# A change to a kernel

A Trainium2 kernel in Tile. Each change is traced through the code before it is run; then its result is given, and at the end why.

## The inputs

From the reference program:

~~~python
kernel_name = 'mk_xattn_ffn_d2_seqx_r4_e822e7'
~~~

The reference program's inputs, by name, type and shape:

~~~text
x: float32 [16, 512, 256]
ctx_1024: float32 [16, 64, 256]
mask_SxS2_bk0: bool [512, 64]
mask_BxS2_bk1: bool [16, 64]
L0_xattn_Wq: float32 [256, 256]
L0_xattn_bq: float32 [256]
L0_xattn_Wk: float32 [256, 256]
L0_xattn_bk: float32 [256]
L0_xattn_Wv: float32 [256, 256]
L0_xattn_bv: float32 [256]
L0_xattn_Wo: float32 [256, 256]
L0_xattn_bo: float32 [256]
L0_ffn_Wr: float32 [256, 8]
L0_ffn_br: float32 [8]
L0_ffn_W_up: float32 [4, 256, 682]
L0_ffn_b_up: float32 [4, 682]
L0_ffn_W_down: float32 [8, 682, 256]
L0_ffn_b_down: float32 [8, 256]
L1_xattn_wq: float32 [256, 256]
L1_xattn_bq: float32 [256]
L1_xattn_wk: float32 [256, 256]
L1_xattn_bk: float32 [256]
L1_xattn_wv: float32 [256, 256]
L1_xattn_bv: float32 [256]
L1_xattn_wo: float32 [256, 256]
L1_xattn_bo: float32 [256]
L1_ffn_Wg: float32 [8, 256, 256]
L1_ffn_Wu: float32 [8, 256, 256]
L1_ffn_Wd: float32 [8, 256, 256]
L1_ffn_Wr: float32 [256, 8]
L1_ffn_temperature: float32 [1]
~~~

## The kernel

This version passes the check below.

~~~python
import math
from contextlib import ExitStack
import numpy as np
import concourse.bass as bass
import concourse.tile as tile
from concourse import mybir
from concourse.masks import make_identity
from concourse._compat import with_exitstack
F32 = mybir.dt.float32
F32R = mybir.dt.float32r
F16 = mybir.dt.float16
BF16 = mybir.dt.bfloat16
I32 = mybir.dt.int32
U8 = mybir.dt.uint8
AF = mybir.ActivationFunctionType
ALU = mybir.AluOpType
AX = mybir.AxisListType
PSUM = bass.MemoryType.PSUM
DRAM = bass.MemoryType.DRAM
P = 128
B, S, D = 16, 512, 256
SK = 64
H, HD = 16, 16
NP = H // 2
VW = 2 * HD + 2
NT = B * S
NJ = S // P
NC = D // P
NE = 8
CAP = NT // NE
F0 = 682
FC = 114
FCH = [(i * FC, min(FC, F0 - i * FC)) for i in range((F0 + FC - 1) // FC)]
NF = len(FCH)
FLAST = FCH[-1][1]
ROW = D + NE
I1 = 256
EPS = 1e-5
NEG = -100000000.0
BIG = 1e30
KR = 96
KM = 4
ESH = 15 * math.log(2.0)
GOLDEN_CENTER = 1.0 / math.e
GOLDEN_LOWER = 0.5 - math.log(4.0 / 3.0)
GOLDEN_UPPER = 0.5
def bc(ap, axis, shape):
    return ap.unsqueeze(axis).to_broadcast(shape)
@with_exitstack
def xattn_moe_kernel(ctx: ExitStack, tc: tile.TileContext, a: dict, out: bass.AP):
    nc = tc.nc
    const = ctx.enter_context(tc.tile_pool(name="const", bufs=1))
    dram = ctx.enter_context(tc.tile_pool(name="dram", bufs=1, space=DRAM))
    x1_d = dram.tile([NT, D], F32, name="x1_d")
    h1_d = dram.tile([NT, ROW], F32, name="h1_d")
    w1_d = dram.tile([NE, P, 3 * 2 * NC * I1], F32, name="w1_d")
    k_d = [dram.tile([2, D, B * SK], F32, name=f"k_d{n}") for n in range(2)]
    nm_d = [dram.tile([B, 32, S], F32, name=f"nm_d{n}") for n in range(2)]
    ident = const.tile([P, P], F32, name="ident")
    make_identity(nc, ident)
    esh = const.tile([P, 1], F32, name="esh")
    nc.gpsimd.memset(esh, ESH)
    neg = const.tile([P, 1], F32, name="neg")
    nc.gpsimd.memset(neg, NEG)
    ones2 = const.tile([32, 2, SK], F32, name="ones2")
    nc.gpsimd.memset(ones2, 1.0)
    nc.gpsimd.affine_select(
        out=ones2, in_=ones2, pattern=[[-2, 2], [0, SK]], compare_op=ALU.is_ge,
        fill=0.0, base=0, channel_multiplier=1,
    )
    nc.gpsimd.affine_select(
        out=ones2, in_=ones2, pattern=[[2, 2], [0, SK]], compare_op=ALU.is_ge,
        fill=0.0, base=1, channel_multiplier=-1,
    )
    ksts, vbds = [], []
    for i in range(2):
        k = const.tile([P, NP, 2 * SK], F32R, name=f"kst{i}")
        nc.vector.memset(k.bitcast(F32), 0.0)
        nc.vector.tensor_copy(
            k[KR:P], bc(ones2.rearrange("r i k -> r (i k)"), 1, [32, NP, 2 * SK])
        )
        ksts.append(k)
        v = const.tile([P, NP, 3, VW], BF16, name=f"vbd{i}")
        nc.vector.memset(v, 0.0)
        nc.vector.memset(v[0:64, :, 0, HD : HD + 1], 1.0)
        nc.vector.memset(v[64:128, :, 0, VW - 1 : VW], 1.0)
        vbds.append(v)
    lay = {}
    def layer(n, pool):
        w = {}
        for k in "qo":
            for s in "hl":
                w[k + s] = pool.tile([P, NC, D], F32R, name=f"w{k}{s}{n}")
        w["v3"] = pool.tile([P, B // 2, 3, D], BF16, name=f"v3{n}")
        w["bq"] = pool.tile([P, NC], F32, name=f"bq{n}")
        w["bo"] = pool.tile([P, D], F32, name=f"bo{n}")
        lay[n] = w
    def products(ps, pairs):
        last = len(pairs) - 1
        for i, ((lh, ll), (rh, rl)) in enumerate(pairs):
            nc.tensor.matmul(ps, lhsT=lh, rhs=rl, start=(i == 0), stop=False)
            nc.tensor.matmul(ps, lhsT=ll, rhs=rh, start=False, stop=False)
            nc.tensor.matmul(ps, lhsT=lh, rhs=rh, start=False, stop=(i == last))
    def layernorm(wk, x, h, act):
        st = wk.tile([P, NJ, 6], F32, tag="ln_st", name="ln_st")
        mv = wk.tile([P, NJ, 2], F32, tag="ln_mv", name="ln_mv")
        ve = wk.tile([P, NJ], F32, tag="ln_ve", name="ln_ve")
        rs = wk.tile([P, NJ], F32, tag="ln_rs", name="ln_rs")
        t = wk.tile([P, NJ], F32, tag="ln_t", name="ln_t")
        for j in range(NJ):
            nc.vector.bn_stats(st[:, j, :], x[:, j, :])
        for j in range(NJ):
            nc.vector.bn_aggr(mv[:, j, :], st[:, j, :])
        v = nc.vector
        v.tensor_scalar(ve, mv[:, :, 1], EPS, None, ALU.add)
        v.tensor_scalar(
            rs.bitcast(I32), ve.bitcast(I32), -0.5, float(0x5F3759DF), ALU.mult, ALU.add
        )
        for _ in range(3):
            v.scalar_tensor_tensor(t, rs, -0.5, rs, ALU.mult, ALU.mult)
            v.tensor_tensor(t, t, ve, ALU.mult)
            v.scalar_tensor_tensor(rs, t, 1.5, rs, ALU.add, ALU.mult)
        if act:
            v.scalar_tensor_tensor(t, mv[:, :, 0], -1.0, rs, ALU.mult, ALU.mult)
            for j in range(NJ):
                nc.scalar.activation(
                    h[:, j, :], x[:, j, :], AF.Identity, bias=t[:, j : j + 1], scale=rs[:, j : j + 1]
                )
        else:
            for j in range(NJ):
                nc.vector.tensor_scalar(
                    h[:, j, :], x[:, j, :], mv[:, j, 0:1], rs[:, j : j + 1], ALU.subtract, ALU.mult
                )
    def split_ps(hi, lo, ps):
        nc.scalar.copy(hi, ps)
        nc.vector.tensor_tensor(lo, ps, hi, ALU.subtract)
    def attention(n, b, wk, bank, x, acc, opt):
        w = lay[n]
        kst, vbd = ksts[b % 2], vbds[b % 2]
        for i in range(2):
            for q, s in enumerate((0, 0, 1)):
                r = 32 * q + 16 * i
                nc.sync.dma_start(
                    out=kst[r : r + 16, :, bass.ts(i, SK)].bitcast(F32),
                    in_=k_d[n][s, :, bass.ts(b, SK)].rearrange("(q i d) k -> i d q k", i=2, d=HD)[i],
                )
        h = wk.tile([P, NJ, D], F32, tag="h", name="h")
        layernorm(wk, x, h, opt["act"])
        nc.gpsimd.tensor_tensor(acc, x, bc(w["bo"], 1, [P, NJ, D]), ALU.add)
        yield
        hT = [wk.tile([P, NC, S], F32R, tag=f"hT{s}", name=f"hT{s}") for s in "hl"]
        for c in range(NC):
            ps = bank("hT")
            for j in range(NJ):
                nc.tensor.transpose(ps[:, bass.ts(j, P)], h[:, j, bass.ts(c, P)], ident)
            split_ps(hT[0][:, c, :], hT[1][:, c, :], ps)
            yield
        q = [wk.tile([P, NC, S], F32R, tag=f"q{s}", name=f"q{s}") for s in "hl"]
        for m in range(NC):
            ps = bank("q")
            products(ps, [
                ((w["qh"][:, c, bass.ts(m, P)], w["ql"][:, c, bass.ts(m, P)]), (hT[0][:, c, :], hT[1][:, c, :]))
                for c in range(NC)
            ])
            bq = w["bq"][:, m : m + 1]
            nc.scalar.activation(q[0][:, m, :], ps, AF.Identity, bias=bq)
            nc.vector.scalar_tensor_tensor(q[1][:, m, :], ps, bq, q[0][:, m, :], ALU.add, ALU.subtract)
            yield
        T = wk.tile([P, NP, S], F32R, tag="T", name="T")
        Tv = T.rearrange("r (m k) t -> r m k t", k=4)
        for i, s in enumerate((0, 1, 0)):
            for k in range(4):
                nc.sync.dma_start(
                    out=Tv[bass.ts(i, 32), :, k, :].bitcast(F32), in_=q[s][bass.ts(k, 32)].bitcast(F32)
                )
        rows = bass.ts(b % 2, SK)
        vsrc = w["v3"][rows, b // 2].rearrange("k t (q i d) -> k i q t d", i=2, d=HD)
        nc.vector.tensor_copy(vbd[0:64, :, :, 0:HD], vsrc[:, 0])
        nc.vector.tensor_copy(vbd[64:128, :, :, HD + 1 : VW - 1], vsrc[:, 1])
        hidden, penT = None, None
        if n == 1:
            hidden, pen = opt["hidden"](wk, b)
            ps = bank("pen")
            for j in range(NJ):
                nc.tensor.transpose(ps[:, bass.ts(j, P)], pen[:, j].rearrange("p i k -> p (i k)"), ident)
            penT = wk.tile([P, S], F32, tag="penT", name="penT")
            nc.scalar.copy(penT, ps)
        yield
        yield
        mx = wk.tile([P, NJ, H], F32, tag="mx", name="mx")
        nm = wk.tile([P, NJ, 2, 2, NP], F32R, tag="nm", name="nm")
        for j in range(NJ):
            for g in range(2):
                sc = bank("sc")
                for k in range(4):
                    p = 4 * g + k
                    nc.tensor.matmul(
                        sc[:, bass.ts(k, P)], lhsT=T[:KR, p, bass.ts(j, P)], rhs=kst[:KR, p, :],
                        start=True, stop=True,
                    )
                scv = sc.rearrange("p (h k) -> p h k", k=SK)
                if n == 1:
                    nc.vector.copy_predicated(
                        scv, bc(hidden[:, j, :], 1, [P, 8, SK]), bc(neg, 2, [P, 8, SK])
                    )
                nc.vector.tensor_reduce(mx[:, j, bass.ts(g, 8)], scv, AX.X, ALU.max)
                yield
        for i in range(2):
            m = mx.rearrange("p j (q i) -> p i j q", i=2)[:, i]
            nc.vector.tensor_scalar(nm[:, :, i, 0, :], m, -1.0, None, ALU.mult)
        for i in range(2):
            m = mx.rearrange("p j (q i) -> p i j q", i=2)[:, i]
            nc.vector.scalar_tensor_tensor(nm[:, :, i, 1, :], m, -1.0, nm[:, :, i, 0, :], ALU.mult, ALU.subtract)
        ps = bank("nm")
        for j in range(NJ):
            nc.tensor.transpose(
                ps[:32, bass.ts(j, P)], nm[:, j].rearrange("p i s q -> p (i s q)").bitcast(F32), ident
            )
        nmT = wk.tile([32, S], F32, tag="nmT", name="nmT")
        nc.scalar.copy(nmT, ps[:32, :])
        nc.sync.dma_start(out=nm_d[n][b], in_=nmT)
        nc.sync.dma_start(
            out=T[KR : KR + KM].bitcast(F32), in_=nm_d[n][b].rearrange("(r q) t -> r q t", q=NP)
        )
        yield
        yield
        yield
        eh = wk.tile([P, NP, S], F16, tag="eh", name="eh")
        el = wk.tile([P, NP, S], F16, tag="el", name="el")
        for p in range(NP):
            ps = bank("sT")
            nc.tensor.matmul(ps, lhsT=kst[: KR + KM, p, :], rhs=T[: KR + KM, p, :], start=True, stop=True)
            e = wk.tile([P, S], F32, tag="e", name="e", bufs=3)
            if n == 1:
                nc.vector.scalar_tensor_tensor(e, ps, 0.0, penT, ALU.min, ALU.add)
                nc.scalar.activation(e, e, AF.Exp, bias=esh)
            else:
                nc.scalar.activation(e, ps, AF.Exp, bias=esh)
            opt["copy_e"](eh[:, p, :], e)
            nc.gpsimd.tensor_tensor(el[:, p, :], e, eh[:, p, :], ALU.subtract)
            yield
        yield
        for jj in range(NJ // 2):
            o = wk.tile([P, 2, D], F32, tag="o", name="o")
            for k in range(2):
                j = 2 * jj + k
                js = bass.ts(j, P)
                ov = o[:, k, :].rearrange("p (h d) -> p h d", d=HD)
                if opt["wide"]:
                    for g in range(2):
                        av = bank("av")[:, : 4 * 3 * VW].rearrange("p (q w) -> p q w", q=4)
                        for i in range(4):
                            p = 4 * g + i
                            vb = vbd[:, p].rearrange("k t w -> k (t w)")
                            nc.tensor.matmul(av[:, i], lhsT=eh[:, p, js], rhs=vb, start=True, stop=False)
                            nc.tensor.matmul(
                                av[:, i, : 2 * VW], lhsT=el[:, p, js], rhs=vb[:, : 2 * VW], start=False, stop=True
                            )
                        avv = av.rearrange("p q (t i d) -> p t q i d", t=3, i=2)
                        rc = wk.tile([P, 8], F32, tag="rc", name="rc")
                        og = ov[:, bass.ts(g, 8), :]
                        og4 = og.rearrange("p (q i) d -> p q i d", i=2)
                        nc.vector.reciprocal(rc.rearrange("p (q i) -> p q i", i=2), avv[:, 0, :, :, HD])
                        nc.vector.tensor_copy(og4, avv[:, 2, :, :, :HD])
                        nc.vector.tensor_tensor(og4, avv[:, 1, :, :, :HD], og4, ALU.add)
                        nc.vector.tensor_tensor(og4, avv[:, 0, :, :, :HD], og4, ALU.add)
                        nc.vector.tensor_tensor(og, og, bc(rc, 2, [P, 8, HD]), ALU.mult)
                        yield
                else:
                    av = bank("av")
                    for p in range(NP):
                        terms = [(eh, 2), (el, 1), (eh, 1), (el, 0), (eh, 0)]
                        for i, (t, v) in enumerate(terms):
                            nc.tensor.matmul(
                                av[:, bass.ts(p, VW)], lhsT=t[:, p, js], rhs=vbd[:, p, v, :],
                                start=(i == 0), stop=(i == len(terms) - 1),
                            )
                    avv = av[:, : H * (HD + 1)].rearrange("p (h d) -> p h d", d=HD + 1)
                    rc = wk.tile([P, H], F32, tag="rc", name="rc")
                    nc.vector.reciprocal(rc, avv[:, :, HD])
                    nc.vector.tensor_tensor(ov, avv[:, :, 0:HD], bc(rc, 2, [P, H, HD]), ALU.mult)
                    yield
            yield
            ps = bank("oT")
            for k in range(2):
                for c in range(NC):
                    nc.tensor.transpose(ps[:, bass.ts(2 * k + c, P)], o[:, k, bass.ts(c, P)], ident)
            oT = [wk.tile([P, 2 * NC, P], F32R, tag=f"oT{s}", name=f"oT{s}") for s in "hl"]
            split_ps(oT[0].rearrange("p a t -> p (a t)"), oT[1].rearrange("p a t -> p (a t)"), ps)
            yield
            ps = bank("o")
            for k in range(2):
                products(ps[:, bass.ts(k, D)], [
                    ((oT[0][:, 2 * k + c, :], oT[1][:, 2 * k + c, :]), (w["oh"][:, c, :], w["ol"][:, c, :]))
                    for c in range(NC)
                ])
            av2 = acc[:, 2 * jj : 2 * jj + 2, :].rearrange("p j d -> p (j d)")
            nc.vector.tensor_tensor(av2, ps, av2, ALU.add)
            yield
    def prepare(n, sp, bank):
        w = lay[n]
        nc.sync.dma_start(out=w["bo"], in_=a[f"bo{n}"].partition_broadcast(P))
        nc.sync.dma_start(out=w["bq"], in_=a[f"bq{n}"])
        nc.vector.tensor_scalar(w["bq"], w["bq"], 0.25, None, ALU.mult)
        bk = sp.tile([P, NC], F32, name=f"bk{n}")
        nc.sync.dma_start(out=bk, in_=a[f"bk{n}"])
        bv = sp.tile([P, D], F32, name=f"bv{n}")
        nc.sync.dma_start(out=bv, in_=a[f"bv{n}"].partition_broadcast(P))
        cx = sp.tile([P, NC, B * SK], F32, tag="big", name="cx")
        nc.sync.dma_start(out=cx, in_=a["ctxT"].rearrange("(c p) k -> p c k", p=P))
        cT = [sp.tile([P, NC, B * SK], F32R, tag=f"cT{s}", name=f"cT{s}") for s in "hl"]
        def load(k, hi, lo, scale=1.0):
            t = sp.tile([P, NC, D], F32, tag="wst", name="wst", bufs=2)
            nc.sync.dma_start(out=t, in_=a[f"W{k}{n}"].rearrange("(c p) m -> p c m", p=P))
            nc.scalar.activation(hi, t, AF.Copy, scale=scale)
            nc.vector.scalar_tensor_tensor(lo, t, scale, hi, ALU.mult, ALU.subtract)
        wk_ = [sp.tile([P, NC, D], F32R, tag=f"wk{s}", name=f"wk{s}") for s in "hl"]
        wv_ = [sp.tile([P, NC, D], F32R, tag=f"wv{s}", name=f"wv{s}") for s in "hl"]
        load("k", *wk_)
        for c in range(NC):
            nc.scalar.copy(cT[0][:, c, :], cx[:, c, :])
            nc.vector.tensor_tensor(cT[1][:, c, :], cx[:, c, :], cT[0][:, c, :], ALU.subtract)
        load("q", w["qh"], w["ql"], 0.25)
        yield
        for m in range(NC):
            for half in range(2):
                cols = bass.ts(half, 512)
                ps = bank("k")
                products(ps, [
                    ((wk_[0][:, c, bass.ts(m, P)], wk_[1][:, c, bass.ts(m, P)]), (cT[0][:, c, cols], cT[1][:, c, cols]))
                    for c in range(NC)
                ])
                kk = [sp.tile([P, 512], F32R, tag=f"kk{s}", name=f"kk{s}", bufs=2) for s in "hl"]
                b1 = bk[:, m : m + 1]
                nc.scalar.activation(kk[0], ps, AF.Identity, bias=b1)
                nc.vector.scalar_tensor_tensor(kk[1], ps, b1, kk[0], ALU.add, ALU.subtract)
                for s in range(2):
                    nc.sync.dma_start(out=k_d[n][s, bass.ts(m, P), cols], in_=kk[s].bitcast(F32))
                yield
        load("v", *wv_)
        load("o", w["oh"], w["ol"])
        yield
        for t in range(B // 2):
            ps = bank("v")
            products(ps[:, :D], [
                ((cT[0][:, c, bass.ts(t, P)], cT[1][:, c, bass.ts(t, P)]), (wv_[0][:, c, :], wv_[1][:, c, :]))
                for c in range(NC)
            ])
            v = sp.tile([P, D], F32, tag="vv", name="vv", bufs=2)
            nc.vector.tensor_tensor(v, ps[:, :D], bv, ALU.add)
            nc.vector.tensor_copy(w["v3"][:, t, 0, :], v)
            nc.gpsimd.tensor_tensor(v, v, w["v3"][:, t, 0, :], ALU.subtract)
            nc.vector.tensor_copy(w["v3"][:, t, 1, :], v)
            nc.gpsimd.tensor_tensor(w["v3"][:, t, 2, :], v, w["v3"][:, t, 1, :], ALU.subtract)
            yield
    def copy_dve(o, i):
        nc.vector.tensor_copy(o, i)
    def copy_act(o, i):
        nc.scalar.copy(o, i)
    hp = ctx.enter_context(tc.tile_pool(name="hp", bufs=1))
    gates = hp.tile([P, NJ, NE, B], F32, name="gates")
    with tc.tile_pool(name="wa1", bufs=1) as w1, tc.tile_pool(name="pa", bufs=8, space=PSUM) as pa:
        stack = ctx.enter_context(ExitStack())
        def bank(name):
            return pa.tile([P, 512], F32, tag="bank", name=name)
        layer(0, w1)
        with tc.tile_pool(name="setup0", bufs=1) as sp:
            for _ in prepare(0, sp, bank):
                pass
        wk = stack.enter_context(tc.tile_pool(name="wa", bufs=2))
        wr0 = w1.tile([P, NC, NE], F32, name="wr0")
        nc.sync.dma_start(out=wr0, in_=a["Wr0"].rearrange("(c p) e -> p c e", p=P))
        br0 = w1.tile([P, NE], F32, name="br0")
        nc.sync.dma_start(out=br0, in_=a["br0"].partition_broadcast(P))
        sh = [P, NJ, NE]
        opt0 = {"act": True, "copy_e": copy_act, "wide": False}
        def block(b):
            x = wk.tile([P, NJ, D], F32, tag="x", name="x")
            nc.sync.dma_start(out=x, in_=a["x"][b].rearrange("(p j) d -> p j d", j=NJ))
            acc = wk.tile([P, NJ, D], F32, tag="acc", name="acc", bufs=4)
            yield from attention(0, b, wk, bank, x, acc, opt0)
            nc.sync.dma_start(out=x1_d[bass.ts(b, S), :].rearrange("(p j) d -> p j d", j=NJ), in_=acc)
            h1 = wk.tile([P, NJ, ROW], F32, tag="h1", name="h1")
            layernorm(wk, acc, h1[:, :, 0:D], True)
            yield
            hT = wk.tile([P, NC, S], F32, tag="h1T", name="h1T", bufs=1)
            for c in range(NC):
                ps = bank("h1T")
                for j in range(NJ):
                    nc.tensor.transpose(ps[:, bass.ts(j, P)], h1[:, j, bass.ts(c, P)], ident)
                nc.scalar.copy(hT[:, c, :], ps)
                yield
            ps = bank("r")
            for j in range(NJ):
                for c in range(NC):
                    nc.tensor.matmul(
                        ps[:, bass.ts(j, NE)], lhsT=hT[:, c, bass.ts(j, P)], rhs=wr0[:, c, :],
                        start=(c == 0), stop=(c == NC - 1),
                    )
            z = wk.tile(sh, F32, tag="z", name="z")
            nc.vector.tensor_tensor(
                z, ps[:, : NJ * NE].rearrange("p (j e) -> p j e", e=NE), bc(br0, 1, sh), ALU.add
            )
            zs = wk.tile([P, NJ], F32, tag="zs", name="zs")
            nc.vector.tensor_reduce(zs, z, AX.X, ALU.max)
            nc.gpsimd.tensor_tensor(z, z, bc(zs, 2, sh), ALU.subtract)
            nc.scalar.activation(z, z, AF.Exp)
            yield
            zr = wk.tile([P, NJ], F32, tag="zr", name="zr")
            nc.vector.tensor_reduce(zr, z, AX.X, ALU.add)
            nc.vector.reciprocal(zr, zr)
            nc.gpsimd.tensor_tensor(h1[:, :, D:ROW], z, bc(zr, 2, sh), ALU.mult)
            nc.gpsimd.tensor_tensor(gates[:, :, :, b], z, bc(zr, 2, sh), ALU.mult)
            nc.sync.dma_start(out=h1_d[bass.ts(b, S), :].rearrange("(p j) d -> p j d", j=NJ), in_=h1)
            yield
        def pipeline(gens, lag):
            active, tick = [], 0
            gens = list(gens)
            while gens or active:
                if gens and tick % lag == 0:
                    active.append(gens.pop(0))
                for g in list(active):
                    if next(g, "end") == "end":
                        active.remove(g)
                tick += 1
        pipeline([block(b) for b in range(B)], 15)
        stack.close()
    layer(1, ctx.enter_context(tc.tile_pool(name="lay1", bufs=1)))
    with tc.tile_pool(name="wb1", bufs=1) as w1, tc.tile_pool(name="wbw", bufs=2) as wp, \
            tc.tile_pool(name="pb", bufs=8, space=PSUM) as pb:
        def bank(name):
            return pb.tile([P, 512], F32, tag="bank", name=name)
        stackb = ctx.enter_context(ExitStack())
        grp = w1.tile([P, 8, 16], F32, name="grp")
        nc.gpsimd.memset(grp, 1.0)
        nc.gpsimd.affine_select(
            out=grp, in_=grp, pattern=[[-16, 8], [0, 16]], compare_op=ALU.is_ge,
            fill=0.0, base=0, channel_multiplier=1,
        )
        nc.gpsimd.affine_select(
            out=grp, in_=grp, pattern=[[16, 8], [0, 16]], compare_op=ALU.is_ge,
            fill=0.0, base=15, channel_multiplier=-1,
        )
        bup = w1.tile([P, NE // 2, NF], F32, name="bup")
        nc.sync.dma_start(out=bup, in_=a["b_up"])
        def split_w(hi, lo, t):
            nc.scalar.copy(hi, t)
            nc.gpsimd.tensor_tensor(lo, t, hi, ALU.subtract)
        def load_up(g):
            w = [wp.tile([P, NC, F0], F32R, tag=f"wup{s}", name=f"wup{s}") for s in "hl"]
            for c in range(NC):
                t = wp.tile([P, F0], F32, tag="wst", name="wst")
                nc.sync.dma_start(out=t, in_=a["W_up"][g, bass.ts(c, P), :])
                split_w(w[0][:, c, :], w[1][:, c, :], t)
            return w
        def load_down(e):
            w = [wp.tile([P, NF, D], F32R, tag=f"wdn{s}", name=f"wdn{s}") for s in "hl"]
            full = (NF - 1) * FC
            t = wp.tile([P, NF, D], F32, tag="wst2", name="wst2", bufs=1)
            nc.sync.dma_start(
                out=t[:FC, : NF - 1, :], in_=a["W_down"][e, :full, :].rearrange("(c p) d -> p c d", p=FC)
            )
            nc.sync.dma_start(out=t[:FLAST, NF - 1, :], in_=a["W_down"][e, full:, :])
            nc.sync.dma_start(out=t[FLAST : FLAST + 1, NF - 1, :], in_=a["b_down"][e : e + 1, :])
            split_w(w[0][:FC, : NF - 1], w[1][:FC, : NF - 1], t[:FC, : NF - 1])
            r = FLAST + 1
            split_w(w[0][:r, NF - 1], w[1][:r, NF - 1], t[:r, NF - 1])
            return w
        wups = {0: load_up(0)}
        wdns = {0: load_down(0)}
        posf = w1.tile([P, NJ, NE, B], F32, name="posf")
        with tc.tile_pool(name="tk", bufs=1) as tk, tc.tile_pool(name="setup1", bufs=1) as sp:
            low = tk.tile([P, P], F32, name="low")
            nc.gpsimd.affine_select(
                out=low, in_=grp.rearrange("p h s -> p (h s)"), pattern=[[1, P]],
                compare_op=ALU.is_gt, fill=0.0, base=0, channel_multiplier=-1,
            )
            same = grp.rearrange("p h s -> p (h s)")
            v = tk.tile([P, P, NJ], F32, name="v")
            ps = bank("ps_g")
            for j in range(NJ):
                nc.tensor.transpose(ps[:, bass.ts(j, P)], gates[:, j].rearrange("p e b -> p (e b)"), ident)
            nc.vector.tensor_copy(v.rearrange("r p j -> r j p"), ps.rearrange("r (j p) -> r j p", j=NJ))
            v = v.rearrange("r p j -> r (p j)")
            def over_rows(m, x, name):
                t = bank(name)
                nc.tensor.matmul(t[:, 0:1], lhsT=m, rhs=x, start=True, stop=True)
                return t[:, 0:1]
            kv = prepare(1, sp, bank)
            thr = tk.tile([P, 1], I32, name="thr")
            nc.vector.memset(thr, 0)
            with tc.tile_pool(name="tk2", bufs=2) as t2:
                for bit in range(29, -1, -1):
                    cand = t2.tile([P, 1], I32, tag="cand", name="cand")
                    nc.vector.tensor_scalar(cand, thr, 1 << bit, None, ALU.bitwise_or)
                    ge = t2.tile([P, S], F32, tag="ge", name="ge")
                    cnt = t2.tile([P, 1], F32, tag="cnt", name="cnt")
                    nc.vector.tensor_scalar(
                        ge, v, cand.bitcast(F32), None, ALU.is_ge, ALU.add, accum_out=cnt
                    )
                    tot = over_rows(same, cnt, "ps_n")
                    keep = t2.tile([P, 1], I32, tag="keep", name="keep")
                    nc.vector.tensor_scalar(keep, tot, float(CAP), None, ALU.is_ge)
                    nc.vector.copy_predicated(thr, keep, cand)
                    if bit % 2 == 0:
                        next(kv, None)
            for _ in kv:
                pass
            thf = thr.bitcast(F32)
            gt = tk.tile([P, S], F32, name="gt")
            ngt = tk.tile([P, 1], F32, name="ngt")
            nc.vector.tensor_scalar(gt, v, thf, None, ALU.is_gt, ALU.add, accum_out=ngt)
            eq = tk.tile([P, S], F32, name="eq")
            nc.vector.tensor_scalar(eq, v, thf, None, ALU.is_equal)
            zero = tk.tile([P, S], F32, name="zero")
            nc.gpsimd.memset(zero, 0.0)
            run = tk.tile([P, S], F32, name="run")
            nc.vector.tensor_tensor_scan(run, eq, zero, 0.0, ALU.add, ALU.add)
            room = tk.tile([P, 1], F32, name="room")
            nc.vector.tensor_scalar(room, over_rows(same, ngt, "ps_gt"), -1.0, float(CAP), ALU.mult, ALU.add)
            nc.vector.tensor_tensor(room, room, over_rows(low, run[:, S - 1 : S], "ps_eq"), ALU.subtract)
            sel = tk.tile([P, S], F32, name="sel")
            nc.vector.scalar_tensor_tensor(sel, run, room, eq, ALU.is_le, ALU.mult)
            nc.vector.tensor_tensor(sel, sel, gt, ALU.add)
            run2 = tk.tile([P, S], F32, name="run2")
            nc.vector.tensor_tensor_scan(run2, sel, zero, 0.0, ALU.add, ALU.add)
            off = tk.tile([P, 1], F32, name="off")
            nc.vector.tensor_copy(off, over_rows(low, run2[:, S - 1 : S], "ps_off"))
            slot = tk.tile([P, P, NJ], F32, name="slot")
            nc.vector.scalar_tensor_tensor(
                slot.rearrange("r p j -> r (p j)"), run2, off, sel, ALU.add, ALU.mult
            )
            ps = bank("ps_s")
            for j in range(NJ):
                nc.tensor.transpose(ps[:, bass.ts(j, P)], slot[:, :, j], ident)
            nc.vector.tensor_copy(posf.rearrange("p j e b -> p (j e b)"), ps)
        flat = "p j e b -> p (j e b)"
        posi = w1.tile([P, NJ, NE, B], I32, name="posi")
        lo = w1.tile([P, NJ, NE, B], F16, name="lo")
        hi = w1.tile([P, NJ, NE, B], F16, name="hi")
        part = w1.tile([P, NJ * NE * B], I32, name="part")
        nc.vector.tensor_scalar(posi, posf, 1.0, None, ALU.subtract)
        nc.vector.tensor_scalar(part, posi.rearrange(flat), 127, None, ALU.bitwise_and)
        nc.vector.tensor_copy(lo.rearrange(flat), part)
        nc.vector.tensor_scalar(part, posi.rearrange(flat), 7, None, ALU.arith_shift_right)
        nc.vector.tensor_copy(hi.rearrange(flat), part)
        iota = w1.tile([P, P], F16, name="iota")
        nc.gpsimd.iota(iota, [[1, P]], base=0, channel_multiplier=0, allow_small_or_imprecise_dtypes=True)
        rowi = w1.tile([P, NJ], I32, name="rowi")
        nc.gpsimd.iota(rowi, [[1, NJ]], base=0, channel_multiplier=NJ)
        rowp = w1.tile([P, 2, NJ], I32, name="rowp")
        nc.vector.tensor_scalar(rowp[:, 0], rowi, 7, None, ALU.arith_shift_right)
        nc.vector.tensor_scalar(rowp[:, 1], rowi, 127, None, ALU.bitwise_and)
        tokf = w1.tile([P, 2, NJ], F32, name="tokf")
        nc.vector.tensor_copy(tokf, rowp)
        blk = w1.tile([P, B], F32, name="blk")
        nc.gpsimd.iota(blk, [[4, B]], base=0, channel_multiplier=0, allow_small_or_imprecise_dtypes=True)
        tokhi = w1.tile([P, NJ, B], F16, name="tokhi")
        nc.vector.tensor_tensor(
            tokhi, bc(tokf[:, 0], 2, [P, NJ, B]), bc(blk, 1, [P, NJ, B]), ALU.add
        )
        toklo = w1.tile([P, NJ], F16, name="toklo")
        nc.vector.tensor_copy(toklo, tokf[:, 1])
        NS = CAP // P
        wk = stackb.enter_context(tc.tile_pool(name="wb", bufs=2))
        wm = stackb.enter_context(tc.tile_pool(name="wbm", bufs=1))
        def select(e):
            ohi = wk.tile([P, NJ, B, 2, NS], F16, tag="ohi", name="ohi")
            for j in range(NJ):
                nc.vector.tensor_tensor(
                    ohi[:, j, :, 0], bc(hi[:, j, e, :], 2, [P, B, NS]), bc(iota[:, :NS], 1, [P, B, NS]), ALU.is_equal
                )
            for j in range(NJ):
                nc.gpsimd.tensor_tensor(
                    ohi[:, j, :, 1], ohi[:, j, :, 0], bc(toklo[:, j : j + 1], 2, [P, B, NS]), ALU.mult
                )
            for j in range(NJ):
                nc.gpsimd.tensor_tensor(
                    ohi[:, j, :, 0], ohi[:, j, :, 0], bc(tokhi[:, j], 2, [P, B, NS]), ALU.mult
                )
            pid = bank("ps_id")
            nb = 8
            for j in range(NJ):
                for b0 in range(0, B, nb):
                    olo = wk.tile([P, nb, P], F16, tag="olo", name="olo")
                    nc.vector.tensor_tensor(
                        olo, bc(lo[:, j, e, b0 : b0 + nb], 2, [P, nb, P]), bc(iota, 1, [P, nb, P]), ALU.is_equal
                    )
                    for b in range(b0, b0 + nb):
                        nc.tensor.matmul(
                            pid[:, : 2 * NS], lhsT=olo[:, b - b0, :], rhs=ohi[:, j, b].rearrange("p s n -> p (s n)"),
                            start=(j == 0 and b == 0), stop=(j == NJ - 1 and b == B - 1),
                        )
            part = wk.tile([P, NS], F32, tag="part", name="part")
            nc.vector.tensor_copy(part, pid[:, NS : 2 * NS])
            idx = wk.tile([P, NS], I32, tag="idx", name="idx", bufs=3)
            nc.vector.scalar_tensor_tensor(idx, pid[:, :NS], 128.0, part, ALU.mult, ALU.add)
            toks = []
            for t in range(NS):
                tok = wk.tile([P, ROW], F32, tag="tok", name="tok", bufs=12)
                nc.gpsimd.indirect_dma_start(
                    out=tok, out_offset=None, in_=h1_d[:, :],
                    in_offset=bass.IndirectOffsetOnAxis(ap=idx[:, t : t + 1], axis=0),
                )
                toks.append(tok)
            return idx, toks
        mids = []
        for i in range(2):
            mh = wm.tile([P, NF, 512], F32R, name=f"midh{i}")
            ml = wm.tile([P, NF, 512], F32R, name=f"midl{i}")
            nc.vector.memset(mh[96:128, NF - 1, :].bitcast(F32), 1.0)
            nc.vector.memset(ml[96:128, NF - 1, :].bitcast(F32), 0.0)
            mids.append((mh, ml))
        def split_expert(e):
            for i, k in enumerate(("Wg", "Wu", "Wd")):
                t = wp.tile([P, NC * I1], F32, tag="w1t", name="w1t")
                nc.sync.dma_start(
                    out=t.rearrange("p (c i) -> p c i", c=NC), in_=a[k][e].rearrange("(c p) i -> p c i", p=P)
                )
                w = wp.tile([P, 2, NC * I1], F32R, tag="w1s", name="w1s")
                s = 0.5 if k == "Wd" else 1.0
                nc.scalar.activation(w[:, 0], t, AF.Copy, scale=s)
                nc.vector.scalar_tensor_tensor(w[:, 1], t, s, w[:, 0], ALU.mult, ALU.subtract)
                nc.sync.dma_start(
                    out=w1_d[e, :, i * 2 * NC * I1 : (i + 1) * 2 * NC * I1],
                    in_=w.rearrange("p s k -> p (s k)").bitcast(F32),
                )
                yield
        def background():
            for e in range(NE):
                yield from split_expert(e)
        bg = background()
        chosen = {0: select(0)}
        for e in range(NE):
            if e + 1 < NE:
                chosen[e + 1] = select(e + 1)
                wdns[e + 1] = load_down(e + 1)
                if e % 2 == 1:
                    wups[(e + 1) // 2] = load_up((e + 1) // 2)
            g = e // 2
            idx, toks = chosen.pop(e)
            wup, wdn = wups[g], wdns.pop(e)
            for half in range(CAP // 512):
                tT = [wk.tile([P, NC, 512], F32R, tag=f"tT{s}", name=f"tT{s}") for s in "hl"]
                for c in range(NC):
                    ps = bank("ps_tT")
                    for i in range(4):
                        nc.tensor.transpose(ps[:, bass.ts(i, P)], toks[4 * half + i][:, bass.ts(c, P)], ident)
                    split_ps(tT[0][:, c, :], tT[1][:, c, :], ps)
                mh, ml = mids[half]
                for f, (f0, fs) in enumerate(FCH):
                    ps = bank("ps_up")
                    products(ps[:fs, :], [
                        ((wup[0][:, c, f0 : f0 + fs], wup[1][:, c, f0 : f0 + fs]), (tT[0][:, c, :], tT[1][:, c, :]))
                        for c in range(NC)
                    ])
                    m = wk.tile([P, 512], F32, tag="m", name="m", bufs=3)
                    nc.scalar.activation(m[:fs], ps[:fs, :], AF.Silu, bias=bup[:fs, g, f : f + 1])
                    nc.scalar.copy(mh[:fs, f, :], m[:fs])
                    nc.vector.tensor_tensor(ml[:fs, f, :], m[:fs], mh[:fs, f, :], ALU.subtract)
                next(bg, None)
                for i in range(4):
                    t = 4 * half + i
                    ps = bank("ps_dn")
                    ks = [fs + 1 if f == NF - 1 else fs for f, (f0, fs) in enumerate(FCH)]
                    products(ps[:, :D], [
                        ((mh[:k, f, bass.ts(i, P)], ml[:k, f, bass.ts(i, P)]), (wdn[0][:k, f, :], wdn[1][:k, f, :]))
                        for f, k in enumerate(ks)
                    ])
                    y = wk.tile([P, D], F32, tag="y", name="y", bufs=4)
                    nc.vector.tensor_scalar(y, ps[:, :D], toks[t][:, D + e : D + e + 1], None, ALU.mult)
                    nc.gpsimd.indirect_dma_start(
                        out=x1_d[:, :],
                        out_offset=bass.IndirectOffsetOnAxis(ap=idx[:, t : t + 1], axis=0),
                        in_=y, in_offset=None, compute_op=ALU.add,
                    )
                next(bg, None)
        for _ in bg:
            pass
        stackb.close()
    with tc.tile_pool(name="wc", bufs=1) as wk, tc.tile_pool(name="wc1", bufs=1) as w1, \
            tc.tile_pool(name="pc", bufs=3, space=PSUM) as pc:
        def bank(name):
            return pc.tile([P, 512], F32, tag="bank", name=name)
        wr16 = w1.tile([P, NC, 2 * NE], F32R, name="wr16")
        wrt = w1.tile([P, NC, NE], F32, name="wrt")
        nc.sync.dma_start(out=wrt, in_=a["Wr1"].rearrange("(c p) e -> p c e", p=P))
        nc.vector.tensor_copy(wr16[:, :, 0:NE], wrt)
        nc.vector.tensor_tensor(wr16[:, :, NE:], wrt, wr16[:, :, 0:NE], ALU.subtract)
        rtemp = w1.tile([P, 1], F32, name="rtemp")
        nc.sync.dma_start(out=rtemp, in_=a["temperature"].partition_broadcast(P))
        nc.vector.reciprocal(rtemp, rtemp)
        nc.vector.tensor_scalar(rtemp, rtemp, -1.0, None, ALU.mult)
        hq8 = w1.tile([P, NJ, SK], U8, name="hq8")
        nc.sync.dma_start(out=hq8, in_=a["mask_q"].rearrange("(p j) k -> p j k", j=NJ))
        hq = w1.tile([P, NJ, SK], F32, name="hq")
        nc.vector.tensor_scalar(hq, hq8, -1.0, 1.0, ALU.mult, ALU.add)
        hb8 = w1.tile([P, B, SK], U8, name="hb8")
        nc.sync.dma_start(
            out=hb8.rearrange("p b k -> p (b k)"),
            in_=a["mask_b"].rearrange("b k -> (b k)").partition_broadcast(P),
        )
        hb = w1.tile([P, B, SK], BF16, name="hb")
        nc.vector.tensor_scalar(hb, hb8, -1.0, 1.0, ALU.mult, ALU.add)
        def hidden(wk, b):
            hi = wk.tile([P, NJ, SK], I32, tag="hid", name="hid")
            hf = wk.tile([P, NJ, SK], F32, tag="hidf", name="hidf")
            sh = [P, NJ, SK]
            nc.vector.tensor_tensor(hf, hq, bc(hb[:, b, :], 1, sh), ALU.max)
            nc.vector.tensor_copy(hi, hf)
            al = wk.tile([P, NJ], F32, tag="hida", name="hida")
            nc.vector.tensor_reduce(al, hf, AX.X, ALU.min)
            nc.vector.tensor_scalar(al, al, BIG, -BIG, ALU.mult, ALU.add)
            pen = wk.tile([P, NJ, 2, SK], F32, tag="pen", name="pen")
            for i in range(2):
                nc.gpsimd.tensor_tensor(pen[:, :, i, :], hf, bc(al, 2, sh), ALU.mult)
            return hi, pen
        before = w1.tile([P, NE, NE], F32, name="before")
        nc.gpsimd.memset(before, 1.0)
        nc.gpsimd.affine_select(
            out=before, in_=before, pattern=[[1, NE], [-1, NE]], compare_op=ALU.is_gt,
            fill=0.0, base=0, channel_multiplier=0,
        )
        sh = [P, NJ, NE]
        sh4 = [P, NJ, NE, NE]
        def routing(z):
            def small(name, shape=sh):
                return wk.tile(shape, F32, tag=name, name=name)
            inh = small("r_inh")
            nc.vector.tensor_scalar(inh, z, rtemp, 80.0, ALU.mult, ALU.min)
            nc.scalar.activation(inh, inh, AF.Exp)
            nc.vector.tensor_scalar(inh, inh, 1.0, None, ALU.add)
            nc.vector.reciprocal(inh, inh)
            zone = small("r_zone")
            nc.vector.tensor_scalar(zone, inh, GOLDEN_UPPER, None, ALU.is_le)
            nc.vector.scalar_tensor_tensor(zone, inh, GOLDEN_LOWER, zone, ALU.is_ge, ALU.mult)
            dist = small("r_dist")
            nc.vector.tensor_scalar(dist, inh, GOLDEN_CENTER, None, ALU.subtract)
            nc.vector.scalar_tensor_tensor(dist, dist, -1.0, dist, ALU.mult, ALU.max)
            wt = wk.tile(sh, F32, tag="r_w", name="r_w", bufs=2)
            nc.scalar.activation(wt, dist, AF.Exp, scale=-1.0 / 0.1)
            fb = small("r_fb")
            nc.scalar.activation(fb, dist, AF.Exp, scale=-1.0 / 0.3)
            nc.gpsimd.tensor_tensor(wt, wt, zone, ALU.mult)
            yield
            c1, c2 = small("r_c1", sh4), small("r_c2", sh4)
            other, own = bc(fb, 2, sh4), bc(fb, 3, sh4)
            nc.vector.tensor_tensor(c1, other, own, ALU.is_gt)
            nc.vector.tensor_tensor(c2, other, own, ALU.is_equal)
            nc.gpsimd.tensor_tensor(c2, c2, bc(before, 1, sh4), ALU.mult)
            nc.gpsimd.tensor_tensor(c1, c1, c2, ALU.add)
            yield
            rank = small("r_rank")
            nc.vector.tensor_reduce(rank, c1, AX.X, ALU.add)
            nc.vector.scalar_tensor_tensor(fb, rank, 1.5, fb, ALU.is_lt, ALU.mult)
            sums = small("r_sum", [P, NJ])
            def normalise(t):
                nc.vector.tensor_reduce(sums, t, AX.X, ALU.add)
                nc.vector.tensor_scalar(sums, sums, 1e-8, None, ALU.max)
                nc.vector.reciprocal(sums, sums)
                nc.vector.tensor_tensor(t, t, bc(sums, 2, sh), ALU.mult)
            normalise(fb)
            yield
            none = small("r_none", [P, NJ])
            nc.vector.tensor_reduce(none, wt, AX.X, ALU.add)
            nc.vector.tensor_scalar(none, none, 1e-8, None, ALU.is_lt)
            nc.vector.tensor_tensor(fb, fb, bc(none, 2, sh), ALU.mult)
            nc.vector.tensor_tensor(wt, wt, fb, ALU.add)
            normalise(wt)
            yield
            return wt
        opt1 = {"act": False, "copy_e": copy_act, "wide": True, "hidden": hidden}
        def attended(b, res):
            x = wk.tile([P, NJ, D], F32, tag="x", name="x2")
            nc.sync.dma_start(out=x, in_=x1_d[bass.ts(b, S), :].rearrange("(p j) d -> p j d", j=NJ))
            acc = wk.tile([P, NJ, D], F32, tag="acc", name="acc", bufs=2)
            yield from attention(1, b, wk, bank, x, acc, opt1)
            h3 = wk.tile([P, NJ, D], F32, tag="h", name="h3")
            layernorm(wk, acc, h3, False)
            yield
            hT = [wk.tile([P, NC, S], F32R, tag=f"h3T{s}", name=f"h3T{s}", bufs=2) for s in "hl"]
            for c in range(NC):
                ps = bank("h3T")
                for j in range(NJ):
                    nc.tensor.transpose(ps[:, bass.ts(j, P)], h3[:, j, bass.ts(c, P)], ident)
                split_ps(hT[0][:, c, :], hT[1][:, c, :], ps)
                yield
            ps = bank("zT")
            for c in range(NC):
                nc.tensor.matmul(ps[: 2 * NE, :], lhsT=wr16[:, c, :], rhs=hT[0][:, c, :], start=(c == 0), stop=False)
                nc.tensor.matmul(
                    ps[:NE, :], lhsT=wr16[:, c, :NE], rhs=hT[1][:, c, :], start=False, stop=(c == NC - 1)
                )
            zT = wk.tile([2 * NE, S], F32, tag="zT", name="zT")
            nc.scalar.copy(zT, ps[: 2 * NE, :])
            yield
            ps = bank("z")
            for j in range(NJ):
                nc.tensor.transpose(ps[:, bass.ts(j, 2 * NE)], zT[:, bass.ts(j, P)], ident[: 2 * NE, : 2 * NE])
            zv = ps[:, : NJ * 2 * NE].rearrange("p (j s e) -> p s j e", s=2, e=NE)
            z = wk.tile(sh, F32, tag="z", name="z")
            nc.vector.tensor_copy(z, zv[:, 1])
            nc.vector.tensor_tensor(z, zv[:, 0], z, ALU.add)
            yield
            wt = yield from routing(z)
            res[b] = (acc, hT, wt)
        def weights(e):
            w = wk.tile([P, 3, 2, NC, I1], F32R, tag="wexp", name="wexp", bufs=2)
            nc.sync.dma_start(
                out=w.rearrange("p m s c i -> p (m s c i)").bitcast(F32), in_=w1_d[e]
            )
            return w
        res = {}
        for _ in attended(0, res):
            pass
        NSTEP = 60
        w = weights(0)
        for b in range(B):
            acc, hT, wt = res.pop(b)
            nxt = attended(b + 1, res) if b + 1 < B else iter(())
            state = [0.0]
            def advance(k):
                state[0] += k
                while state[0] >= 1:
                    state[0] -= 1
                    next(nxt, None)
            pend = None
            def down(pend):
                hh, w, e = pend
                for jj in range(NJ // 2):
                    ps = pc.tile([P, 512], F32, tag="dn", name="dn", bufs=2)
                    for k in range(2):
                        js = bass.ts(2 * jj + k, P)
                        products(ps[:, bass.ts(k, D)], [
                            ((hh[i][0][:, js], hh[i][1][:, js]), (w[:, 2, 0, i, :], w[:, 2, 1, i, :]))
                            for i in range(NC)
                        ])
                    for k in range(2):
                        j = 2 * jj + k
                        nc.vector.scalar_tensor_tensor(
                            acc[:, j, :], ps[:, bass.ts(k, D)], wt[:, j, e : e + 1], acc[:, j, :],
                            ALU.mult, ALU.add,
                        )
                    advance(NSTEP / 32)
            for e in range(NE):
                hh = []
                for i in range(NC):
                    gu = []
                    for m in range(2):
                        ps = pc.tile([P, 512], F32, tag="gu", name="gu", bufs=3)
                        products(ps, [
                            ((w[:, m, 0, c, bass.ts(i, P)], w[:, m, 1, c, bass.ts(i, P)]), (hT[0][:, c, :], hT[1][:, c, :]))
                            for c in range(NC)
                        ])
                        gu.append(ps)
                    th = wk.tile([P, S], F32, tag="th", name="th", bufs=2)
                    nc.scalar.activation(th, gu[0], AF.Tanh, scale=0.5)
                    nc.vector.scalar_tensor_tensor(th, th, 1.0, gu[0], ALU.add, ALU.mult)
                    nc.vector.tensor_tensor(th, th, gu[1], ALU.mult)
                    hs = [wk.tile([P, S], F32R, tag=f"hh{s}", name=f"hh{s}", bufs=4) for s in "hl"]
                    nc.scalar.copy(hs[0], th)
                    nc.gpsimd.tensor_tensor(hs[1], th, hs[0], ALU.subtract)
                    hh.append(hs)
                    advance(NSTEP / 32)
                if pend is not None:
                    down(pend)
                pend = (hh, w, e)
                if e + 1 < NE or b + 1 < B:
                    w = weights((e + 1) % NE)
            down(pend)
            for _ in nxt:
                pass
            nc.sync.dma_start(out=out[b].rearrange("(p j) d -> p j d", j=NJ), in_=acc)
def _columns(v):
    return np.ascontiguousarray(np.asarray(v).reshape(NC, P).T)
def kernel(**inputs):
    import concourse.bacc as bacc
    from concourse.bass_utils import run_bass_kernel_spmd
    i = {k: np.asarray(v) for k, v in inputs.items()}
    host = {
        "x": i["x"],
        "ctxT": i["ctx_1024"].reshape(B * SK, D).T,
        "mask_q": i["mask_SxS2_bk0"],
        "mask_b": i["mask_BxS2_bk1"],
    }
    for n in range(2):
        for k in "qkvo":
            host[f"W{k}{n}"] = i[f"L0_xattn_W{k}"] if n == 0 else i[f"L1_xattn_w{k}"].T
            bias = i[f"L{n}_xattn_b{k}"]
            host[f"b{k}{n}"] = _columns(bias) if k in "qk" else bias
    host["Wr0"], host["br0"] = i["L0_ffn_Wr"], i["L0_ffn_br"]
    host["W_up"], host["W_down"], host["b_down"] = i["L0_ffn_W_up"], i["L0_ffn_W_down"], i["L0_ffn_b_down"]
    bup = np.zeros((NE // 2, P, NF), np.float32)
    for f, (f0, fs) in enumerate(FCH):
        bup[:, :fs, f] = i["L0_ffn_b_up"][:, f0 : f0 + fs]
    host["b_up"] = bup.transpose(1, 0, 2)
    host["Wg"], host["Wu"], host["Wd"] = i["L1_ffn_Wg"], i["L1_ffn_Wu"], i["L1_ffn_Wd"]
    host["Wr1"], host["temperature"] = i["L1_ffn_Wr"], i["L1_ffn_temperature"]
    nc = bacc.Bacc("TRN2", target_bir_lowering=False, num_devices=1)
    arrays, aps = {}, {}
    for name, v in host.items():
        v = np.ascontiguousarray(v)
        arrays[f"in_{name}"] = v
        aps[name] = nc.dram_tensor(f"in_{name}", v.shape, mybir.dt.from_np(v.dtype), kind="ExternalInput").ap()
    out = nc.dram_tensor("out_0", (B, S, D), F32, kind="ExternalOutput").ap()
    with tile.TileContext(nc) as tc:
        xattn_moe_kernel(tc, aps, out)
    r = run_bass_kernel_spmd(nc, [arrays], core_ids=[0])
    return r.results[0]["out_0"]
~~~

## The check

Each version is built for the chip and then run in the instruction-level simulator with its race detector on. The run must end, and the outputs must be finite and agree with the reference within bounds. A version can fail by a data race, a semaphore race, a deadlock, NaN or inf, wrong values, a read of memory that it has not written, or a refusal by the build. The simulator fills memory that was never written with NaN and refuses most reads of bytes that still belong to an earlier tile. Tile gives a tile its slot at its first write; tiles of one tag take their slots in the order in which the code first writes them, while other ready work may be reordered; a deadlock over slots is found when the kernel is built.

## Change 1, to the kernel above

~~~diff
--- before.py
+++ after.py
@@ -72,19 +72,27 @@
         out=ones2, in_=ones2, pattern=[[2, 2], [0, SK]], compare_op=ALU.is_ge,
         fill=0.0, base=1, channel_multiplier=-1,
     )
-    ksts, vbds = [], []
-    for i in range(2):
-        k = const.tile([P, NP, 2 * SK], F32R, name=f"kst{i}")
-        nc.vector.memset(k.bitcast(F32), 0.0)
-        nc.vector.tensor_copy(
-            k[KR:P], bc(ones2.rearrange("r i k -> r (i k)"), 1, [32, NP, 2 * SK])
-        )
-        ksts.append(k)
-        v = const.tile([P, NP, 3, VW], BF16, name=f"vbd{i}")
-        nc.vector.memset(v, 0.0)
-        nc.vector.memset(v[0:64, :, 0, HD : HD + 1], 1.0)
-        nc.vector.memset(v[64:128, :, 0, VW - 1 : VW], 1.0)
-        vbds.append(v)
+    users = {}
+    def take(t, b):
+        assert users.get(id(t)) is None, "still in use"
+        users[id(t)] = b
+    def leave(t):
+        users[id(t)] = None
+    def keyed(n, pool, nk, nv):
+        lay[n]["kst"], lay[n]["vbd"] = [], []
+        for i in range(nk):
+            k = pool.tile([P, NP, 2 * SK], F32R, name=f"kst{i}")
+            nc.vector.memset(k.bitcast(F32), 0.0)
+            nc.vector.tensor_copy(
+                k[KR:P], bc(ones2.rearrange("r i k -> r (i k)"), 1, [32, NP, 2 * SK])
+            )
+            lay[n]["kst"].append(k)
+        for i in range(nv):
+            v = pool.tile([P, NP, 3, VW], BF16, name=f"vbd{i}")
+            nc.vector.memset(v, 0.0)
+            nc.vector.memset(v[0:64, :, 0, HD : HD + 1], 1.0)
+            nc.vector.memset(v[64:128, :, 0, VW - 1 : VW], 1.0)
+            lay[n]["vbd"].append(v)
     lay = {}
     def layer(n, pool):
         w = {}
@@ -136,7 +144,8 @@
         nc.vector.tensor_tensor(lo, ps, hi, ALU.subtract)
     def attention(n, b, wk, bank, x, acc, opt):
         w = lay[n]
-        kst, vbd = ksts[b % 2], vbds[b % 2]
+        kst, vbd = w["kst"][b % len(w["kst"])], w["vbd"][b % len(w["vbd"])]
+        take(kst, b)
         for i in range(2):
             for q, s in enumerate((0, 0, 1)):
                 r = 32 * q + 16 * i
@@ -173,10 +182,6 @@
                 nc.sync.dma_start(
                     out=Tv[bass.ts(i, 32), :, k, :].bitcast(F32), in_=q[s][bass.ts(k, 32)].bitcast(F32)
                 )
-        rows = bass.ts(b % 2, SK)
-        vsrc = w["v3"][rows, b // 2].rearrange("k t (q i d) -> k i q t d", i=2, d=HD)
-        nc.vector.tensor_copy(vbd[0:64, :, :, 0:HD], vsrc[:, 0])
-        nc.vector.tensor_copy(vbd[64:128, :, :, HD + 1 : VW - 1], vsrc[:, 1])
         hidden, penT = None, None
         if n == 1:
             hidden, pen = opt["hidden"](wk, b)
@@ -238,7 +243,14 @@
                 nc.scalar.activation(e, ps, AF.Exp, bias=esh)
             opt["copy_e"](eh[:, p, :], e)
             nc.gpsimd.tensor_tensor(el[:, p, :], e, eh[:, p, :], ALU.subtract)
-            yield
+            if p == 4:
+                take(vbd, b)
+                rows = bass.ts(b % 2, SK)
+                vsrc = w["v3"][rows, b // 2].rearrange("k t (q i d) -> k i q t d", i=2, d=HD)
+                nc.vector.tensor_copy(vbd[0:64, :, :, 0:HD], vsrc[:, 0])
+                nc.vector.tensor_copy(vbd[64:128, :, :, HD + 1 : VW - 1], vsrc[:, 1])
+            yield
+        leave(kst)
         yield
         for jj in range(NJ // 2):
             o = wk.tile([P, 2, D], F32, tag="o", name="o")
@@ -296,6 +308,8 @@
                 ])
             av2 = acc[:, 2 * jj : 2 * jj + 2, :].rearrange("p j d -> p (j d)")
             nc.vector.tensor_tensor(av2, ps, av2, ALU.add)
+            if jj == NJ // 2 - 1:
+                leave(vbd)
             yield
     def prepare(n, sp, bank):
         w = lay[n]
@@ -364,6 +378,7 @@
         def bank(name):
             return pa.tile([P, 512], F32, tag="bank", name=name)
         layer(0, w1)
+        keyed(0, w1, 3, 2)
         with tc.tile_pool(name="setup0", bufs=1) as sp:
             for _ in prepare(0, sp, bank):
                 pass
@@ -423,7 +438,7 @@
                     if next(g, "end") == "end":
                         active.remove(g)
                 tick += 1
-        pipeline([block(b) for b in range(B)], 15)
+        pipeline([block(b) for b in range(B)], 12)
         stack.close()
     layer(1, ctx.enter_context(tc.tile_pool(name="lay1", bufs=1)))
     with tc.tile_pool(name="wb1", bufs=1) as w1, tc.tile_pool(name="wbw", bufs=2) as wp, \
@@ -682,6 +697,7 @@
             tc.tile_pool(name="pc", bufs=3, space=PSUM) as pc:
         def bank(name):
             return pc.tile([P, 512], F32, tag="bank", name=name)
+        keyed(1, w1, 1, 1)
         wr16 = w1.tile([P, NC, 2 * NE], F32R, name="wr16")
         wrt = w1.tile([P, NC, NE], F32, name="wrt")
         nc.sync.dma_start(out=wrt, in_=a["Wr1"].rearrange("(c p) e -> p c e", p=P))
~~~

### Trace

1. The hunks in order.
 - Setup: the const tiles `kst0/1` and `vbd0/1` go. `take`, `leave` and `keyed` come in.
 - `attention` head: the key tile is picked by `b % len(w["kst"])`, with `take(kst, b)`.
 - After the `T` DMAs: the two copies into `vbd` are removed.
 - `eh` loop: the copies return at `p == 4` after `take(vbd, b)`. `leave(kst)` follows the loop.
 - Last `jj`: `leave(vbd)`.
 - Phase A: `keyed(0, w1, 3, 2)` in pool `wa1`, and the lag goes from 15 to 12.
 - Phase C: `keyed(1, w1, 1, 1)` in pool `wc1`.

2. Names and closures. `keyed` reads `lay`, which is bound (`lay = {}`) before any call. `layer(0, w1)` precedes `keyed(0, ...)`, and `layer(1, ...)` precedes phase C. The names `kst0..2` and `vbd0..1` differ from every other name in `wa1`, and `kst0`, `vbd0` are likewise new in `wc1`. `users` is keyed by `id(t)`; both `lay` entries keep the tiles alive, so no id is reused.

3. First writers. Is each byte of a key tile written before `kst[: KR + KM]` is read? `memset` fills all 128 partitions, the copy `k[KR:P]` puts `ones2` in rows 96..127, and each block's six DMAs fill rows 0..95 in the diagonal columns. The off-diagonal columns keep the zero from `memset` in all three tiles, since every DMA for half `i` writes rows `32q+16i` and columns `bass.ts(i, SK)` alone. For `vbd`, the ones at `HD` (low half) and `VW - 1` (high half) lie outside the copied ranges `0:HD` and `HD+1:VW-1`. Closed.

4. Segment count of layer 0 attention, numbering a segment by the yield that ends it.
 - Layernorm 1; hT 2, 3; q 4, 5; the two yields after T 6, 7.
 - Scores 8..15; nm and its extra yields 16, 17, 18.
 - The `eh` loop 19..26, so `p == 4` is segment 23.
 - `leave(kst)` is in segment 27.
 - Each `jj` has 5 yields (two `av`, one bare, oT, o): 28..32 and 33..37. `leave(vbd)` is in segment 37.
 - The tail runs 38..42.
 Segment s of block b runs at tick 12b + s - 1.

5. Does the `assert` in `take` fire on `kst`? Block 0 takes at tick 0 and leaves at tick 26. Block 3, the next user of slot 0, takes at 36. Middle: block 7 takes slot 1 at 84 and leaves at 110; block 10 takes it at 120. Last: block 12 takes slot 0 at 144 and leaves at 170; block 15 takes at 180. Two slots would have clashed at tick 24, but there are three.

6. The same for `vbd`: block 0 takes at tick 22 and leaves at 36; block 2 takes at 46. Block 13 takes at 178 and leaves at 192; block 15 takes at 202. No assertion fires. In each case the old block's reads are earlier in program order than the new writes, so the tracked write-after-read dependency points forwards and holds the data.

7. Is the moved copy still ahead of its readers? The readers are the `av` matmuls from segment 28, issued after segment 23 of the same generator. The copy's source `w["v3"][rows, b // 2]` was written by `prepare`, and `rows = bass.ts(b % 2, SK)` still follows block parity, independent of tile count. The operands are unchanged SBUF bf16 copies on VectorE with one input, legal as before; the neighbours in the loop do not touch `vbd` or `v3`.

8. Does lag 12 make a two-slot tag need a slot that is released only by later code? The two-slot distance is 24 ticks.
 - `T`: first written in segment 6, last read in segment 26. Block 0 ends at tick 25, block 2 writes at tick 29.
 - `eh`/`el`: written from segment 19, last read in segment 34. Block 0 ends at tick 33, block 2 begins at 42.
 - `h` spans segments 1..3, `hT` 2..5, `q` 4..6, `mx`/`nm` 8..16, `h1` 38..42, `z` 41..42: all shorter than 24.
 - `o`: two per block, in ticks 27..30 and 32..35; the next block starts at 39.
 - `acc` with four slots: segments 1..38, last read at tick 37; block 4 writes at 48.
 - `h1T` with one slot: ticks 38..40; the next writes at 50.
 - `x` ends within segment 1.
 Every slot's last reader precedes its next first writer in the code, so no wait cycle forms.

9. PSUM. Each `bank` tile is written and evacuated within one segment, with eight slots of 512 fp32, one bank each. A faster lag changes the interleaving but leaves no bank held across a yield.

10. Space in phase A, bytes per partition, small tiles rounded to 32.
 - const: 512 + 32 + 32 + 512 = 1088. `gates`: 2048.
 - `wa1`: weights 8192, `v3` 12288, `bq` 32, `bo` 1024, `wr0` 64, `br0` 32 = 21632; `kst` 3 × 4096 = 12288; `vbd` 2 × 1632 = 3264. Together 37184.
 - `wa`: h 8192, ln 448, hT 16384, q 16384, T 32768, mx 512, nm 1024, nmT 4096, eh/el 32768, e 6144, o 4096, rc 128, oT 8192, x 8192, acc 16384, h1 8448, h1T 4096, z/zs/zr 384 = 168640.
 - Total 1088 + 2048 + 37184 + 168640 = 208960.
 The Trainium skill's SBUF page gives 224 KiB active less 16 KiB of descriptor scratch, about 208 KiB. The remainder is about 3,900 bytes, so it fits, narrowly. `setup0` shares the phase only before `wa` opens and is far smaller.

11. Space in phases B and C. Const loses 2 × 4096 + 2 × 1632 = 11456. Phase B gains that; phase C adds back 5728, so both shrink.

12. Phase C with one key tile and one value tile. Does `attended(b + 1)` start while block b's attention is unfinished? `attended(0, res)` is drained first, and each `nxt` is drained by `for _ in nxt` before the next is created. So `take` finds None every time: 0 leaves before 1 takes, 7 before 8, 14 before 15. `b % 1` is 0. The DMA rewriting `kst` for b + 1 follows the `sT` matmuls of b in program order and waits on them through tracking.

13. Pool move. `kst` and `vbd` of layer 0 die with `wa1`. Layer 1 reads `lay[1]["kst"]`, built anew in `wc1` before `attended(0, res)`. `ones2` stays in const, so its read in phase C is valid. No user of the removed `ksts` or `vbds` remains.

14. Weighing. The riskiest new access is the `kst` DMA of block b + 3 over block b's tile; it closes at tick 36 against `leave` at tick 26, with tracked dependencies behind it. The remaining uncertainty is the space margin of about 3,900 bytes. The forecast is that this version passes.

Verdict before the run: it passes the check (chance of passing: 91 in 100).

### Result

The version passed the check.

## Why change 1 passed

A near version produced NaN or inf:

~~~text
NonfiniteError: eh_558 has 925 nonfinite elements, 1.41143798828125%
~~~

From that version to this one (the hunks that bear on the fault; 2 others are left out):

~~~diff
--- before.py
+++ after.py
@@ -73,17 +73,25 @@
         fill=0.0, base=1, channel_multiplier=-1,
     )
-    ksts, vbds = [], []
-    for i in range(2):
-        k = const.tile([P, NP, 2 * SK], F32R, name=f"kst{i}")
-        nc.vector.memset(k.bitcast(F32), 0.0)
-        nc.vector.tensor_copy(
-            k[KR:P], bc(ones2.rearrange("r i k -> r (i k)"), 1, [32, NP, 2 * SK])
-        )
-        ksts.append(k)
-        v = const.tile([P, NP, 3, VW], BF16, name=f"vbd{i}")
-        nc.vector.memset(v, 0.0)
-        nc.vector.memset(v[0:64, :, 0, HD : HD + 1], 1.0)
-        nc.vector.memset(v[64:128, :, 0, VW - 1 : VW], 1.0)
-        vbds.append(v)
+    users = {}
+    def take(t, b):
+        assert users.get(id(t)) is None, "still in use"
+        users[id(t)] = b
+    def leave(t):
+        users[id(t)] = None
+    def keyed(n, pool, nk, nv):
+        lay[n]["kst"], lay[n]["vbd"] = [], []
+        for i in range(nk):
+            k = pool.tile([P, NP, 2 * SK], F32R, name=f"kst{i}")
+            nc.vector.memset(k.bitcast(F32), 0.0)
+            nc.vector.tensor_copy(
+                k[KR:P], bc(ones2.rearrange("r i k -> r (i k)"), 1, [32, NP, 2 * SK])
+            )
+            lay[n]["kst"].append(k)
+        for i in range(nv):
+            v = pool.tile([P, NP, 3, VW], BF16, name=f"vbd{i}")
+            nc.vector.memset(v, 0.0)
+            nc.vector.memset(v[0:64, :, 0, HD : HD + 1], 1.0)
+            nc.vector.memset(v[64:128, :, 0, VW - 1 : VW], 1.0)
+            lay[n]["vbd"].append(v)
     lay = {}
     def layer(n, pool):
@@ -137,5 +145,6 @@
     def attention(n, b, wk, bank, x, acc, opt):
         w = lay[n]
-        kst, vbd = ksts[b % 2], vbds[b % 2]
+        kst, vbd = w["kst"][b % len(w["kst"])], w["vbd"][b % len(w["vbd"])]
+        take(kst, b)
         for i in range(2):
             for q, s in enumerate((0, 0, 1)):
@@ -174,8 +183,4 @@
                     out=Tv[bass.ts(i, 32), :, k, :].bitcast(F32), in_=q[s][bass.ts(k, 32)].bitcast(F32)
                 )
-        rows = bass.ts(b % 2, SK)
-        vsrc = w["v3"][rows, b // 2].rearrange("k t (q i d) -> k i q t d", i=2, d=HD)
-        nc.vector.tensor_copy(vbd[0:64, :, :, 0:HD], vsrc[:, 0])
-        nc.vector.tensor_copy(vbd[64:128, :, :, HD + 1 : VW - 1], vsrc[:, 1])
         hidden, penT = None, None
         if n == 1:
@@ -239,5 +244,12 @@
             opt["copy_e"](eh[:, p, :], e)
             nc.gpsimd.tensor_tensor(el[:, p, :], e, eh[:, p, :], ALU.subtract)
-            yield
+            if p == 4:
+                take(vbd, b)
+                rows = bass.ts(b % 2, SK)
+                vsrc = w["v3"][rows, b // 2].rearrange("k t (q i d) -> k i q t d", i=2, d=HD)
+                nc.vector.tensor_copy(vbd[0:64, :, :, 0:HD], vsrc[:, 0])
+                nc.vector.tensor_copy(vbd[64:128, :, :, HD + 1 : VW - 1], vsrc[:, 1])
+            yield
+        leave(kst)
         yield
         for jj in range(NJ // 2):
@@ -365,4 +379,5 @@
             return pa.tile([P, 512], F32, tag="bank", name=name)
         layer(0, w1)
+        keyed(0, w1, 3, 2)
         with tc.tile_pool(name="setup0", bufs=1) as sp:
             for _ in prepare(0, sp, bank):
~~~

The risky place is block b + 2 at lag 12 while block b still uses its key tile. Segment s of block b runs at tick 12b + s - 1. Block 0 reads `kst` in its `eh` loop at ticks 18 to 25, and block 2 issues its key DMAs at tick 24.

The near version took `ksts[b % 2]`, so block 2 replaced block 0's keys after p = 6 was issued and before p = 7. Tile's dependencies follow program order, so that p = 7 matmul got another block's keys with block 0's negated maxima. Those maxima no longer bound the scores. `Exp` with `bias=esh` puts the true maximum near 2^15, so a sufficiently larger score overflows the F16 `eh`. This fits `eh_558 has 925 nonfinite elements`; which block that tile belongs to is not printed.

`keyed(0, w1, 3, 2)` with `b % len(w["kst"])` moves the next writer to block 3, tick 36. The near version also copied values in segment 6: block 2 at tick 29, ahead of block 0's reads at ticks 32 and 33. The copy at `p == 4` moves that to tick 46. At lag 15 two slots sufficed: keys at tick 30, values at 35. The deciding rule comes from the code: program order must put every old read before the overwrite.

On a chip. No chip run of this version is shown, and a pass in the simulator leaves that open.

The trace in hindsight. The forecast was right. Steps 4 and 5 decided it: the segment count gives block 0's last key read at tick 25 and the next writer of its slot at tick 36, and step 5 notes that two slots clash at tick 24, the near version's fault. Step 6 closes the value tile (36 against 46).

The sum in step 10 recounts to 208960 bytes, and the pass settles the doubt over the margin of about 3,900 bytes as far as the build goes. No step rested on left-out lines.

To carry over. When a pipeline's lag is shortened over fixed tiles chosen by block index modulo a count, compare the tick of the next overwrite of each slot with the tick of its last read. Tile orders accesses by program order and cannot restore values overwritten too early in that order.
